# A change to a kernel

A Trainium2 kernel in raw Bass. Each change is traced through the code before it is run; then its result is given, and at the end why.

## The inputs

From the reference program:

~~~python
kernel_name = 'mk_macaron_d1_jaxref_r8_1dba58'
~~~

The reference program's inputs, by name, type and shape:

~~~text
L0_attn_x: float32 [8, 512, 128]
L0_attn_Wq: float32 [128, 128]
L0_attn_Wk: float32 [128, 128]
L0_attn_Wv: float32 [128, 128]
L0_attn_Wgamma: float32 [128, 16]
L0_attn_Wf1: float32 [128, 8]
L0_attn_Wf2: float32 [8, 128]
L0_attn_Wog1: float32 [128, 8]
L0_attn_Wog2: float32 [8, 128]
L0_attn_norm_w: float32 [128]
L0_attn_Wo: float32 [128, 128]
L0_ffn_router_w: float32 [128, 8]
L0_ffn_w1: float32 [8, 128, 512]
L0_ffn_w2: float32 [8, 512, 128]
L0_ffn_bias: float32 [1, 1, 128]
~~~

## The kernel

This version passes the check below. Parts that the changes do not touch are left out, as marked.

~~~python
from contextlib import ExitStack
import numpy as np
import concourse.bass as bass
from concourse import mybir
from concourse.alu_op_type import AluOpType as ALU
F32 = mybir.dt.float32
BF16 = mybir.dt.bfloat16
U32 = mybir.dt.uint32
ACT = mybir.ActivationFunctionType
AX = mybir.AxisListType.X
P = 128
D = 128
NB = 8
NT = 512
H, HD = 16, 8
T = NB * NT
NTILE = T // P
NG = NTILE // 4
E = 8
FF = 512
NF = FF // P
CAP = T // E
NJ = CAP // P
# ... lines 24 to 28 left out
COL = {}
# ... lines 30 to 35 left out
def constant_table():
    t = np.zeros((P, NCONST), np.float32)
    def put(name, a):
        lo, hi = COL[name]
# ... lines 40 to 58 left out
        self.eng, self.sem, self.base, self.n = eng, sem, 0, 0
# ... lines 60 to 80 left out
QT = NTILE // 4
NY = 8
SPLIT = NRUN - 2
# ... lines 84 to 88 left out
class Placed:
    def __init__(self, nc, ctx, name, sem):
        def sb(n, shape, dt=F32):
            return ctx.enter_context(nc.sbuf_tensor(f"{name}_{n}", shape, dt))
        self.shifted = sb("shifted", [P, NTILE, E])
        self.work = sb("work", [P, NTILE, E])
        self.rowmax = sb("rowmax", [P, RANKS, NTILE])
        self.order = sb("order", [P, RANKS, NTILE])
# ... lines 97 to 105 left out
        self.raised = sb("exponentials", [P, NTILE, E])
        self.top = sb("second_exponential", [P, NTILE])
        self.share = sb("share", [P, NTILE])
        self.hi = sb("hi", [P, RANKS, NTILE])
        self.lo = sb("lo", [P, RANKS, NTILE])
# ... lines 111 to 114 left out
        self.shift_known = sem("logits_shifted")
# ... lines 116 to 126 left out
def ffn(nc, g, name, w1, w2, out=None, load=None, weights=None, attended=False):
    with ExitStack() as ctx:
        def sb(n, shape, dt=F32):
            return ctx.enter_context(nc.sbuf_tensor(f"{name}_{n}", shape, dt))
        sem = g.ffn_sem
        R = Placed(nc, ctx, name, sem)
        xn = g.xnT[:, :, :].rearrange("p b (q d) -> p (b q) d", d=D)
        cols = sb("cols", [P, 2, 4 * P])
        stat_work = sb("stat_work", [P, 8, NTILE])
# ... lines 136 to 143 left out
        bank = [ctx.enter_context(nc.psum_tensor(f"{name}_bank{n}", [P, CAP], F32)) for n in range(8)]
        ps_in, ps_h, ps_y = bank[0:2], bank[2:6], bank[6:8]
        psT = bank[0:2]
        logits = bank[4][:, 0:NTILE * E].rearrange("p (t e) -> p t e", e=E)
# ... lines 148 to 155 left out
        rows_ready = sem("rows_normalised")
        transposed = sem("rows_transposed")
        cols_ready = sem("columns_copied")
        scored = sem("logits_done")
# ... lines 160 to 181 left out
        first = load is not None
        rows_last = [sem(f"rows_normalised_by_{e}") for e in ("gpsimd", "vector")]
        offsets_ready = sem("offsets_ready")
        projected = sem("last_projected")
        last_bank = [bank[n][:, :].rearrange("p (j e) -> p j e", j=2) for n in (2, 3, 6, 7)]
# ... lines 187 to 193 stand in the diff
        def rank_rows(eng, k, q):
            eng.dma_start(rows[:, quarter(q), :],
# ... lines 196 to 198 left out
        def _(sp):
            def load_weights(r):
                u = r % 4
                sp.dma_start(w1s[:, u, :], w1[r % E, :, :]).then_inc(w_loaded[u], 16)
                sp.dma_start(w2s[:, u, :, :], w2[r % E].rearrange("(b f) c -> f b c", b=NF)).then_inc(w_loaded[u], 16)
            def clear(dram, k, inc):
                half = T // 2
                for h in range(2):
                    lo = k * T + h * half
# ... lines 208 to 255 left out
        def _(pool):
            def dispatch(k, t):
                nc.gpsimd.indirect_dma_start(out=g.xe_dram, out_offset=bass.IndirectOffsetOnAxis(ap=R.slot[:, k, t:t + 1], axis=0),
                                             in_=xn[:, t, :], in_offset=None,
                                             bounds_check=RANKS * T - 1, oob_is_err=False).then_inc(dispatched[k], 16)
# ... lines 261 to 274 left out
            if attended:
                pool.wait_ge(offsets_ready, 1)
                for b in range(NB):
                    n, t = NB + b, 4 * b + 1
                    ins = nc.gpsimd.tensor_scalar(xn[:, t, :], g.x[:, t, :], g.x_scale[:, 0, n:n + 1], g.x_scale[:, 6, n:n + 1],
                                                  ALU.subtract, ALU.mult)
# ... lines 281 to 290 stand in the diff
                for t in range(QT * q, QT * (q + 1)):
                    dispatch(0, t)
# ... lines 293 to 299 left out
            for r in range(NRUN):
                if r % E == 0:
                    pool.wait_ge(R.put_known, r // E + 1)
                scatter(r)
        @block.tensor
        def _(pe):
            def project_last(m):
# ... lines 307 to 328 stand in the diff
                pe.wait_ge(R.chosen[0], q + 1)
                dst = place[0][:, q * QT * E:(q + 1) * QT * E]
                nc.tensor.matmul(dst, g.tri[:, :], R.first[:, q].rearrange("p e t -> p (e t)"), start=True, stop=False)
                for b in range(q):
                    before = R.first_sum[:, b, :, QT - 1:QT].broadcast_to([P, E, QT])
                    nc.tensor.matmul(dst.rearrange("p (e t) -> p e t", e=E), g.ones[:, :], before, start=False, stop=False)
                nc.tensor.matmul(dst, g.ones[:, :], R.first_sum[:, q].rearrange("p e t -> p (e t)"),
                                 start=False, stop=True).then_inc(R.placed[0], 1)
# ... lines 337 to 350 left out
                                           start=(t == 0), stop=(t == NTILE - 1))
                ins.then_inc(R.listed, 1)
# ... lines 353 to 359 stand in the diff
                for j in range(NJ):
                    ins = nc.tensor.transpose(ps_in[u][:, j * P:(j + 1) * P], xe[:, r % 4, j, :], g.c("ident"))
# ... lines 362 to 373 left out
            def down(r):
# ... lines 375 to 383 left out
                for j in range(NJ):
                    dst = ps_in[u] if r >= SPLIT and j >= NJ // 2 else ps_y[u]
# ... lines 386 to 391 left out
            def keep_clock(times, columns, unread):
                for _ in range(times):
                    nc.tensor.matmul(unread[:, 0:columns], g.c("ident"), g.const[:, 0:columns], start=True, stop=True)
            if first:
                pe.wait_ge(zeroed, 1)
                for _ in range(5):
                    nc.tensor.matmul(bank[6][:, :], xe[:, 0, 0, :], xe[:, 0, :, :].rearrange("p j d -> p (j d)"), start=True, stop=True)
                pe.wait_ge(g.consts_loaded, 2 * 16)
                pe.wait_ge(g.copied, 2)
# ... lines 401 to 418 stand in the diff
            keep_clock(15 if first else 38, CAP, bank[6])
            transpose_in(0)
# ... lines 421 to 431 left out
        def _(act):
            def tables():
# ... lines 434 to 436 left out
                nc.scalar.activation(in_psum["bias"], g.bias[:, :], ACT.Copy, scale=0.5).then_inc(tables_ready, 1)
            def normalise_quarter(q):
                act.wait_ge(offsets_ready, q)
                for t in range(QT * q, QT * (q + 1)):
                    ins = nc.scalar.activation(xn[:, t, :], g.x[:, t, :], ACT.Identity, bias=stat_work[:, 7, t:t + 1],
                                               scale=stat_work[:, 6, t:t + 1])
                    if t % 4 == 3:
                        ins.then_inc(rows_ready, 1)
            def root(q):
                act.wait_ge(var_ready, q + 1)
                nc.scalar.activation(stat_work[:, 4, quarter(q)], stat_work[:, 3, quarter(q)], ACT.Sqrt).then_inc(root_ready, 1)
            def root_of_last(n, w):
                act.wait_ge(var_ready, n)
                nc.scalar.activation(w[:, 4, last], w[:, 3, last], ACT.Sqrt).then_inc(root_ready, 1)
            def normalise(q):
# ... lines 452 to 456 left out
                ins.then_inc(rows_ready, 1)
            def columns(n):
                act.wait_ge(transposed, n + 1)
                if n >= 2:
                    act.wait_ge(scored, n - 1)
                nc.scalar.activation(cols[:, n % 2, :], psT[n % 2][:, :], ACT.Copy).then_inc(cols_ready, 1)
# ... lines 463 to 475 stand in the diff
                for src, dst in (("tri", g.tri), ("ones", g.ones)):
                    nc.scalar.activation(dst[:, :], g.c(src), ACT.Copy).then_inc(g.copied, 1)
                for q in range(4):
                    columns(2 * q)
                    columns(2 * q + 1)
                    if q < 3:
                        root(q + 1)
# ... lines 483 to 489 stand in the diff
            def row_numbers(k):
                act.wait_ge(R.block_known, k + 1)
                nc.scalar.activation(R.high[:, k, :, 2, :], R.high[:, k, :, 0, :], ACT.Copy, scale=g.c("part")).then_inc(R.rows_scaled, 1)
# ... lines 493 to 516 left out
        def _(dve):
            V = nc.vector
            norm = Chain(dve, step)
            route = Chain(dve, R.step)
            def wide(a, n):
                return a.rearrange("p (t o) -> p t o", o=1).broadcast_to([P, n, E])
            def ramp(n, c):
                return g.c(c).rearrange("p (o e) -> p o e", o=1).broadcast_to([P, n, E])
# ... lines 525 to 543 left out
            def choose_first(q):
                s, d, w = quarter(q), R.shifted[:, quarter(q), :], R.work[:, quarter(q), :]
                dve.wait_ge(scored, 2 * q + 2)
                route(V.tensor_reduce(R.rowmax[:, 0, s], logits[:, s, :], AX, ALU.max))
                V.tensor_tensor(d, logits[:, s, :], wide(R.rowmax[:, 0, s], QT), ALU.subtract).then_inc(R.shift_known, 1)
                dve.wait_ge(R.shift_known, q + 1)
                route(V.scalar_tensor_tensor(w, d, 0.0, ramp(QT, "tieorder"), ALU.is_equal, ALU.mult))
                route(V.tensor_reduce(R.order[:, 0, s], w, AX, ALU.max))
                route(V.tensor_tensor(R.first[:, q].rearrange("p e t -> p t e"), w, wide(R.order[:, 0, s], QT), ALU.is_equal))
                V.tensor_tensor_scan(R.first_sum[:, q].rearrange("p e t -> p (e t)"), g.c("eighth"),
                                     R.first[:, q].rearrange("p e t -> p (e t)"), 0.0, ALU.mult, ALU.add).then_inc(R.chosen[0], 1)
# ... lines 555 to 559 left out
            def attend_last():
                for m in range(4):
                    dve.wait_ge(projected, m + 1)
                    for j in range(2):
                        ins = V.bn_stats(g.out_stats[:, 3 * NB + 2 * m + j, :], last_bank[m][:, j, D:2 * D])
                ins.then_inc(measured, 1)
# ... lines 566 to 571 stand in the diff
                                                 g.x[:, t, :], ALU.mult, ALU.add)
                ins.then_inc(summed_in, 1)
                dve.wait_ge(summed_in, 1)
# ... lines 575 to 578 left out
                variance_of_stats(nc, dve, norm, g.stats[:, last, :], g.x_scale[:, :, last], var_ready)
            def normalise_last():
                scale_of_variance(nc, dve, norm, g.x_scale[:, :, last], root_ready, 2)
                for b in range(NB):
                    n, t = 3 * NB + b, 4 * b + 3
# ... lines 584 to 609 stand in the diff
            def slots(k, s):
                route(V.scalar_tensor_tensor(R.base[:, k, s], R.order[:, k, s], -float(CAP), R.pos[:, k, s], ALU.mult, ALU.add))
                route(V.tensor_scalar(R.over[:, k, s], R.pos[:, k, s], float(CAP), float(EMPTY), ALU.is_ge, ALU.mult))
                V.scalar_tensor_tensor(R.slot[:, k, s], R.base[:, k, s], float(T + k * T), R.over[:, k, s],
                                       ALU.add, ALU.add).then_inc(R.slots_known[k], 1)
# ... lines 615 to 621 left out
            def choose_second():
# ... lines 623 to 627 left out
                else:
                    dve.wait_ge(R.shift_known, 4)
# ... lines 630 to 634 left out
                route(V.tensor_tensor(w, w, ramp(NTILE, "tieorder"), ALU.mult))
# ... lines 636 to 639 left out
            def place_all(k):
                dve.wait_ge(R.placed[k], 1)
                choice = (first_all, R.second[:, :, :])[k]
                route(V.tensor_tensor(R.place[:, :], place[k], choice.rearrange("p e t -> p (e t)"), ALU.mult))
                route(V.tensor_reduce(R.pos[:, k, :], R.place[:, :].rearrange("p (e t) -> p t e", e=E), AX, ALU.add))
                slots(k, slice(0, NTILE))
# ... lines 646 to 656 left out
            def slot_blocks():
                lo, hi, pos = R.lo[:, :, :], R.hi[:, :, :], R.pos[:, :, :]
# ... lines 659 to 680 left out
            def put_list(k):
# ... lines 682 to 685 left out
                V.scalar_tensor_tensor(f[:, k, 1], f[:, k, 1], float(P), f[:, k, 2], ALU.mult, ALU.add).then_inc(R.list_step, 1)
                dve.wait_ge(R.list_step, 3 * k + 2)
                V.scalar_tensor_tensor(f[:, k, 0], f[:, k, 0], -float(EMPTY), f[:, k, 1], ALU.mult, ALU.add).then_inc(R.list_step, 1)
                dve.wait_ge(R.list_step, 3 * k + 3)
                V.tensor_scalar(put[:, k * NBLK:(k + 1) * NBLK], f[:, k, 0], float(EMPTY + k * T), None,
                                ALU.add).then_inc(R.put_known, 1)
# ... lines 692 to 702 left out
            def copy_out(r):
                dve.wait_ge(down_done, r + 1)
                if r >= NY:
                    dve.wait_ge(scattered[r % NY], scattered_earlier + NJ * 16 * (r // NY))
                V.tensor_copy(y[:, r % NY, :, :], ps_y[r % 2][:, :].rearrange("p (j d) -> p j d", j=NJ)).then_inc(y_ready, 1)
            def add_bias(q):
                xq = g.x[:, quarter(q), :]
                V.tensor_tensor(xq, xq, in_psum["bias"].rearrange("p (o d) -> p o d", o=1).broadcast_to([P, QT, D]),
                                ALU.add).then_inc(added, 1)
            def add_first(q):
                dve.wait_ge(rows_scaled, q + 1)
                dve.wait_ge(added, q + 1)
                V.tensor_tensor(g.x[:, quarter(q), :], g.x[:, quarter(q), :], rows[:, quarter(q), :], ALU.add).then_inc(first_added, 1)
            def weighted_last(q):
# ... lines 717 to 721 left out
                some = slice(QT * q + QT // 2, QT * (q + 1))
                V.tensor_tensor(g.x[:, some, :], g.x[:, some, :], rows[:, some, :], ALU.add).then_inc(summed, 1)
            if first:
                V.memset(g.W.f2, 0.0).then_inc(g.padding_zeroed, 1)
                V.memset(g.W.og2, 0.0).then_inc(g.padding_zeroed, 1)
# ... lines 727 to 737 stand in the diff
                normalise(0)
                statistics(1)
# ... lines 740 to 787 left out
BT = 64
NBK = NT // BT
NCH = BT // C
GR = NB * NCH
HALF = NCH // 2
# ... lines 793 to 795 left out
def attention_core(nc, g, W):
    with ExitStack() as ctx:
        def sb(n, shape, dt=F32):
            return ctx.enter_context(nc.sbuf_tensor(f"att_{n}", shape, dt))
        def ps(n, shape):
            return ctx.enter_context(nc.psum_tensor(f"att_{n}", shape, F32))
        def sem(n):
            return ctx.enter_context(nc.semaphore(f"att_{n}"))
# ... lines 804 to 814 left out
        X = sb("X", blk)
        YF = sb("Y_and_decay", [P, 2, GR, C + 1])
        tmpx = sb("solve_term_x", [P, GR, C - 1])
        tmpy = sb("solve_term_y", [P, GR, C - 1])
        tmpo = sb("output_term", [P, 2, GR, C - 1])
        ZO = sb("ZO", [P, 3, 2, GR, C])
        Kbar = sb("K_bar", two)
        decay = sb("decay", two)
        xnT = g.xnT
        nrows = sb("normalised", [P, 2, NB, D])
        stat_work = sb("stat_work", [P, 8, NTILE])
# ... lines 826 to 831 left out
        p2 = [ps(f"ps_stage2_{n}", cols512) for n in range(2)]
        pc = [ps(f"ps_u{n}", [P, HD, NB, 2 * C]) for n in range(2)]
        po = ps("ps_o", [P, NB, BT])
        S = ps("ps_states", [P, SLOTS, HD, NB])
# ... lines 836 to 841 left out
        rows_ready = sem("rows_normalised")
        turned = sem("rows_transposed")
        cols_ready = sem("columns_copied")
# ... lines 845 to 854 left out
        act2 = sem("stage2_read_by_scalar")
# ... lines 856 to 890 left out
        o_scaled = sem("output_scales_ready")
        proj_scaled = sem("projection_scaled")
# ... lines 893 to 898 stand in the diff
        K1 = {n: m + 1 for m, n in enumerate(("k", "q", "norm", "gamma", "f", "kinv"))}
        A1 = {n: m + 1 for m, n in enumerate(("k", "q", "norm", "gamma", "f"))}
        K2 = {n: m + 1 for m, n in enumerate(("v", "pa13", "pa2", "pb2", "pb0", "pb13", "og"))}
        A2 = {n: m + 1 for m, n in enumerate(("pa13", "pa2", "pb2", "pb0", "pb13", "og"))}
        Xps = p2[0][:, :].rearrange("p (g t) -> p g t", t=C)
        fill_bank = [p1[0]] * 8 + [p1[0], p1[1]] * 2
        def flat(t):
            return t.rearrange("p a b -> p (a b)")
        def fill(n):
            return fill_bank[n][:, :].rearrange("p (j e) -> p j e", j=2)
        def fills_at(i, c):
            if i == NBK - 2:
                return c // 2 if c >= 0 and c % 2 == 0 else None
            return 7 + c if i == NBK - 1 and 1 <= c <= 4 else None
# ... lines 913 to 927 left out
        def act2_count(j, n):
            return len(A2) * j + A2[n]
        def grid(t):
            return t.rearrange("p (b n) t -> p b n t", b=NB)
        def chunk(t, c, width):
            part = grid(t)[:, :, c, :]
# ... lines 934 to 951 left out
        def _(pe):
            hs = g.c("headsum")
            def mm(out, w, x, start=True, stop=True):
                return nc.tensor.matmul(out, w, x, start=start, stop=stop, skip_group_check=not (start and stop))
# ... lines 956 to 959 left out
                nc.tensor.transpose(flat_pc[0:2 * HD, 0:D], W.low, g.c("ident")).then_inc(lowT_turned, 1)
# ... lines 961 to 973 left out
                    ins = nc.tensor.transpose(turn_bank[n][:, P * j:P * (j + 1)], nrows[:, (n // 2) % 2, 4 * (n % 2) + j, :], g.c("ident"))
# ... lines 975 to 992 left out
            def gamma_pass(b):
                pe.wait_ge(act1, act1_count(b, "norm"))
                project(p1[0], P, W.gamma, b).then_inc(pass1, 1)
            def f_pass(b):
                pe.wait_ge(act1, act1_count(b, "q"))
                if b:
                    pe.wait_ge(act2, act2_count(b - 1, "pb0"))
                project(p1[1], P, W.f, b).then_inc(pass1, 1)
# ... lines 1001 to 1007 left out
            def v_pass(j):
                if j == 0:
                    pe.wait_ge(cols_ready, 4)
# ... lines 1011 to 1017 stand in the diff
                pe.wait_ge(pa_ready, j + 1)
                mm(p2[1][:, 0:3 * GR], hs, flat(pa[1][:, :, :]))
                mm(p2[1][:, 3 * GR:4 * GR], hs, flat(pa[3][:, :, :])).then_inc(pass2, 1)
            def pa2_pass(j):
                if j == 0:
                    pe.wait_ge(act1, act1_count(0, "f"))
                elif j == 1:
                    pe.wait_ge(act2, act2_count(0, "og"))
                elif exists(j + 1):
                    pe.wait_ge(act1, act1_count(j + 1, "q"))
                else:
                    pe.wait_ge(act2, act2_count(j - 1, "og"))
                mm(p1[1][:, 0:2 * GR], hs, flat(pa[2][:, :, :])).then_inc(pass2, 1)
            def pb2_pass(j):
                pe.wait_ge(act2, act2_count(j, "pa13"))
                pe.wait_ge(pb_ready, j + 1)
                mm(p2[1][:, 0:2 * GR], hs, flat(pb[2][:, :, :])).then_inc(pass2, 1)
            def pb0_pass(j):
                pe.wait_ge(act2, act2_count(j, "pa2"))
# ... lines 1037 to 1083 left out
            def keep_clock(columns):
                mm(p2[0][:, 0:columns], hs, g.c("collect")[:, 0:columns])
# ... lines 1086 to 1091 left out
            for i in range(-2, NBK):
                j, b = i + 1, i + 2
                for c in range(NCH):
# ... lines 1095 to 1101 left out
                    if exists(b):
# ... lines 1103 to 1128 left out
                        if i == 1 and c in (10, 12):
                            turn(6 if c == 10 else 7)
                        if c == 15:
# ... lines 1132 to 1141 stand in the diff
                        if c == 3 + late(i, "a"):
                            pa2_pass(j)
                        if c == 4 + late(i, "b"):
# ... lines 1145 to 1156 left out
        def _(act):
            def function(fn, out, bank, b, n):
                act.wait_ge(pass1, pass1_count(b, n))
                nc.scalar.activation(out, bank, fn).then_inc(act1, 1)
            def spread_out(dst, bank, lo, d, sign=1.0):
                n = C - d
                src = bank[:, lo:lo + n * GR].rearrange("p (g t) -> p g t", g=GR)
                last = d + (n - 1) * (C + 1) + 1
                return nc.scalar.activation(dst[:, :, d:last:C + 1], src, ACT.Copy, scale=sign)
            def x_to_bank(i, n):
# ... lines 1167 to 1172 left out
                lo = 2 * C * (n % 4)
# ... lines 1174 to 1191 left out
            def normalise(q):
# ... lines 1193 to 1199 left out
                ins.then_inc(rows_ready, 1)
            def columns(n):
                act.wait_ge(turned, n + 1)
                q, lo = n // 2, 4 * (n % 2)
                nc.scalar.activation(xnT[:, lo:lo + 4, P * q:P * (q + 1)], turn_bank[n].rearrange("p (b t) -> p b t", b=4),
                                     ACT.Copy).then_inc(cols_ready, 1)
            def halves(j):
                act.wait_ge(X_solved, j + 1)
                wait(act, ZO_ready, j)
                nc.scalar.activation(flat(X[:, :, :]), p2[0][:, :], ACT.Copy).then_inc(X_copied, 1)
                for h in range(2):
                    wait(act, x_stored[h], 16 * j)
                    src = grid(Xps)[:, :, HALF * h:HALF * (h + 1), :]
# ... lines 1213 to 1218 stand in the diff
                act.wait_ge(o_var, n)
                nc.scalar.activation(g.out_scale[:, 4, s], g.out_scale[:, 3, s], ACT.Sqrt).then_inc(o_root, 1)
            flat_pc = pc[1][:, :, :, :].rearrange("p v b t -> p (v b t)")
            act.wait_ge(lowT_turned, 1)
            nc.scalar.activation(W.lowT, flat_pc[0:2 * HD, 0:D], ACT.Copy).then_inc(lowT_ready, 1)
            act.wait_ge(full_done, 1)
            nc.scalar.activation(W.f, flat_pc[:, D:2 * D], ACT.Copy)
            nc.scalar.activation(W.og, flat_pc[:, 2 * D:3 * D], ACT.Copy).then_inc(full_ready, 1)
# ... lines 1227 to 1229 left out
            for i in range(-2, NBK):
                j, b = i + 1, i + 2
                for c in range(NCH):
# ... lines 1233 to 1273 left out
                    if exists(j):
# ... lines 1275 to 1292 left out
                        if c == 6 + late(i, "b"):
                            act.wait_ge(pass2, pass2_count(j, "pb2"))
                            wait(act, ZO_ready, j)
                            spread_out(B, p2[1], 0, 2).then_inc(act2, 1)
                            act.wait_ge(pass2, pass2_count(j, "pb0"))
                            spread_out(B, p1[1], 0, 0).then_inc(act2, 1)
                        if c == 7 + late(i, "b"):
                            act.wait_ge(pass2, pass2_count(j, "pb13"))
                            spread_out(B, p2[1], 0, 1)
                            spread_out(B, p2[1], 3 * GR, 3).then_inc(act2, 1)
                            act.wait_ge(decay_done, j + 1)
                            nc.scalar.activation(YF[:, j % 2, :, C:C + 1], decay[:, j % 2, :, C - 1:C], ACT.Copy).then_inc(end_decay_ready, 1)
                        if c == 13:
# ... lines 1306 to 1311 stand in the diff
                        output_root(1, slice(0, 2 * NB))
                    if i == NBK - 1 and c == 9:
                        output_root(2, slice(2 * NB, 3 * NB))
            act.wait_ge(x_var, 1)
            nc.scalar.activation(g.x_scale[:, 4, 0:3 * NB], g.x_scale[:, 3, 0:3 * NB], ACT.Sqrt).then_inc(g.x_root, 1)
        @block.gpsimd
        def _(pool):
            G = nc.gpsimd
            link = Chain(pool, pool_step)
            def products_a(j, u):
# ... lines 1322 to 1324 left out
                if j:
                    pool.wait_ge(pass2, pass2_count(j - 1, "pb13"))
# ... lines 1327 to 1331 left out
                for d in range(1, C):
                    last = G.tensor_tensor(pa[d][:, :, :], a[:, u, :, d:C], kd[d], ALU.mult)
# ... lines 1334 to 1344 left out
            def products_b(j, u):
                kd = [k[:, u]] + [t[:, :, :] for t in kds[1:]]
                pool.wait_ge(act1, act1_count(j, "q"))
                for d in range(C):
                    last = G.tensor_tensor(pb[d][:, :, :], q[:, u, :, d:C], kd[d], ALU.mult)
# ... lines 1350 to 1361 left out
            def outputs(j, u, steps):
# ... lines 1363 to 1370 left out
                for s in steps:
                    n = C - s
                    for h in range(2):
# ... lines 1374 to 1376 left out
                        last = G.tensor_tensor((ZO[:, z, h] if s == 0 else tmpo[:, h, :, 0:n]), x, b4[:, :, s, s:C], ALU.mult)
                    if s:
                        link(last)
                        last = G.tensor_tensor(ZO[:, z, :, :, s:C], ZO[:, z, :, :, s:C], tmpo[:, :, :, 0:n], ALU.add)
# ... lines 1381 to 1422 left out
        def _(dve):
# ... lines 1424 to 1459 left out
            def form_E2(n):
# ... lines 1461 to 1466 left out
                lo = C * (c % HALF)
# ... lines 1468 to 1499 left out
            def normalise_first():
                for n in range(NB):
                    ins = V.tensor_scalar(nrows[:, 0, n, :], g.x[:, 4 * n, :], stat_work[:, 0, n:n + 1], stat_work[:, 6, n:n + 1],
                                          ALU.subtract, ALU.mult)
                ins.then_inc(rows_ready, 1)
            def offsets(quarters):
# ... lines 1506 to 1511 stand in the diff
                for j in range(2):
                    ins = V.bn_stats(g.out_stats[:, NB * q + 2 * m + j, :], fill(n)[:, j, D:2 * D])
                ins.then_inc(o_measured, 1)
            def output_variance(lo, hi, part):
                s = slice(NB * lo, NB * hi)
                if part == 0:
                    dve.wait_ge(o_measured, 4 * hi)
                variance_of_stats(nc, dve, link, g.out_stats[:, s, :], g.out_scale[:, :, s], o_var, part)
            def output_scales(n, lo, hi, part):
                s = slice(NB * lo, NB * hi)
                last = scale_of_variance(nc, dve, link, g.out_scale[:, :, s], o_root, n, part)
                if part == 1:
                    last.then_inc(o_scaled, 1)
# ... lines 1525 to 1550 left out
            for i in range(-2, NBK):
                j, b = i + 1, i + 2
                for c in range(NCH):
# ... lines 1554 to 1560 left out
                    if exists(b):
# ... lines 1562 to 1575 left out
                        if c == 15:
                            if i == -2:
                                add_rank(3)
# ... lines 1579 to 1584 stand in the diff
                        if c in (0, 1):
                            output_variance(0, 2, c)
                        if 2 <= c <= 5:
# ... lines 1588 to 1610 left out
def variance_of_stats(nc, dve, link, stats, w, var_ready, part=None):
    V = nc.vector
# ... lines 1613 to 1623 left out
def scale_of_variance(nc, dve, link, w, root_ready, times=1, part=None):
    V = nc.vector
# ... lines 1626 to 1631 left out
    if part != 0:
        link(V.reciprocal(scale, root))
        last = V.tensor_scalar(scale, scale, 2.0, None, ALU.mult)
# ... lines 1635 to 1637 left out
def load_attention_weights(g, sp, Wq, Wk, Wv, Wgamma, Wf1, Wf2, Wog1, Wog2, norm_w, Wo):
    W = g.W
    for dst, src in ((W.q, Wq), (W.k, Wk), (W.v, Wv), (W.gamma_small, Wgamma), (W.low[:, 0:HD], Wf1),
                     (W.low[:, HD:2 * HD], Wog1), (W.wo, Wo), (W.norm, norm_w.rearrange("(p o) -> p o", o=1))):
# ... lines 1642 to 1645 left out
def spread_attention_weights(nc, g, dve):
    W, V = g.W, nc.vector
# ... lines 1648 to 1651 left out
    V.tensor_copy(W.out[:, D:2 * D], g.c("ident")).then_inc(g.weights_made, 1)
    dve.wait_ge(g.weights_made, 3)
def macaron_kernel(nc, x, Wq, Wk, Wv, Wgamma, Wf1, Wf2, Wog1, Wog2, norm_w, Wo, router_w, w1, w2, bias, consts, out):
    g = Shared()
    with ExitStack() as ctx:
        def sb(n, shape, dt=F32):
            return ctx.enter_context(nc.sbuf_tensor(n, shape, dt))
        g.x = sb("x_tokens", [P, NTILE, D])
# ... lines 1660 to 1663 left out
        g.router = sb("router", [P, E])
        g.bias = sb("half_bias", [P, D])
        g.stats = sb("statistics", [P, NTILE, 6])
        g.oT = sb("gated_outputs", [P, NB, NT])
        g.projected = g.oT[:, :, :].rearrange("p n (j d) -> p (n j) d", d=D)
        g.out_scale = sb("output_scales", [P, 8, NTILE])
        g.out_stats = sb("output_statistics", [P, NTILE, 6])
        g.x_scale = sb("sum_scales", [P, 8, NTILE])
        g.xnT = sb("xnT", [P, NB, NT])
        W = g.W = Shared()
        W.q, W.k, W.v, W.gamma, W.wo = (sb(f"weight_{n}", [P, D])[:, :] for n in ("q", "k", "v", "gamma", "out_weighted"))
        W.gamma_small, W.norm = sb("weight_gamma_small", [P, H])[:, :], sb("weight_norm", [P, 1])[:, :]
        W.low = sb("weight_low", [P, 2 * HD])[:, :]
        W.f2, W.og2 = (sb(f"weight_{n}", [2 * HD, D])[:, :] for n in ("f2", "og2"))
# ... lines 1678 to 1683 stand in the diff
        g.y_dram = nc.dram_tensor("expert_outputs", [RANKS * T, D], F32, kind="Internal").ap()
        g.x_spread = [nc.dram_tensor(f"spread_columns{h}", [P, NB * HALF * C], F32, kind="Internal").ap() for h in range(2)]
        out_tiles = out.rearrange("b (n p) d -> (b n) p d", p=P)
        def sem(n):
            return ctx.enter_context(nc.semaphore(n))
# ... lines 1689 to 1696 left out
        g.padding_zeroed = sem("padding_zeroed")
        g.weights_loaded = sem("attention_weights_loaded")
# ... lines 1699 to 1704 stand in the diff
                ffn_sems[n] = sem(f"ffn_{n}")
            return ffn_sems[n]
# ... lines 1707 to 1730 left out
~~~

## The check

Each version is built for the chip and then run in the instruction-level simulator with its race detector on. The run must end, and the outputs must be finite and agree with the reference within bounds. A version can fail by a data race, a semaphore race, a deadlock, NaN or inf, wrong values, a read of memory that it has not written, or a refusal by the build. The simulator fills memory that was never written with NaN and refuses most reads of bytes that still belong to an earlier tile. The race detector takes semaphore waits and drains, with what follows from them, as order. Queue order serves between TensorE's matmuls and transposes, except in the row-tile case below; on another engine it does not order a compute instruction's write after an earlier compute instruction's read, whatever the distance. It also counts as data races, when nothing orders them, two engines on one PSUM bank and 32-partition quadrant, reads included; two matmuls from different row tiles of one tiling mode into one bank and quadrant; and two Pool instructions in which different Q7 cores both read or both write the same 16 partitions, the cores being counted from each operand's start partition. A wait on an engine's compute instruction covers its earlier compute instructions. Most reads of SBUF or PSUM bytes last written under another tensor's name are refused, padding included.

## Change 1, to the kernel above

~~~diff
--- before.py
+++ after.py
@@ -187,7 +187,7 @@
         first_all = R.first[:, :, :, :].rearrange("p q e t -> p (q e t)").rearrange("p (e t) -> p e t", e=E)
         first_all_sum = R.first_sum[:, :, :, :].rearrange("p q e t -> p (q e t)").rearrange("p (e t) -> p e t", e=E)
         last = slice(3 * NB, 4 * NB)
-        logits_last = bank[3][:, 0:NTILE * E].rearrange("p (t e) -> p t e", e=E)
+        scores_last = bank[5][:, 0:NB * E].rearrange("p (b e) -> p b e", e=E)
         block = ctx.enter_context(nc.Block(no_gpsimd_drain=first))
         def quarter(q):
             return slice(QT * q, QT * (q + 1))
@@ -281,10 +281,12 @@
                 ins.then_inc(rows_last[0], 1)
                 pool.wait_ge(rows_last[0], 1)
                 pool.wait_ge(rows_ready, 2)
-                pool.wait_ge(rows_last[1], 1)
                 pool.wait_ge(R.slots_known[0], 1)
-                for t in range(NTILE):
-                    dispatch(0, t)
+                for q in range(4):
+                    if q == 3:
+                        pool.wait_ge(rows_last[1], 1)
+                    for b in range(NB):
+                        dispatch(0, 4 * b + q)
             for q in range(0 if attended else 4):
                 pool.wait_ge(rows_ready, 2 * q + 2)
                 pool.wait_ge(R.slots_known[0], q + 1)
@@ -307,22 +309,21 @@
                 for j in range(2):
                     ins = nc.tensor.matmul(last_bank[m][:, j, :], g.oT[:, 2 * m + j, 3 * P:4 * P], g.W.out, start=True, stop=True)
                 ins.then_inc(projected, 1)
-            def tile(n, j):
-                return 4 * (4 * (n % 2) + j) + n // 2 if attended else 4 * n + j
+            def score_last():
+                for b in range(NB):
+                    ins = nc.tensor.matmul(scores_last[:, b, :], g.oT[:, b, 3 * P:4 * P], g.W.out_router, start=True, stop=True)
+                ins.then_inc(scored, 1)
             def transposes(n):
-                if attended:
-                    pe.wait_ge(*((rows_ready, 1), (rows_last[0], 1), (rows_ready, 2), (rows_last[1], 1))[n // 2])
-                else:
-                    pe.wait_ge(rows_ready, n + 1)
+                pe.wait_ge(rows_ready, n + 1)
                 if n >= 2:
                     pe.wait_ge(cols_ready, n - 1)
                 for j in range(4):
-                    ins = nc.tensor.transpose(psT[n % 2][:, j * P:(j + 1) * P], xn[:, tile(n, j), :], g.c("ident"))
+                    ins = nc.tensor.transpose(psT[n % 2][:, j * P:(j + 1) * P], xn[:, 4 * n + j, :], g.c("ident"))
                 ins.then_inc(transposed, 1)
             def score(n):
                 pe.wait_ge(cols_ready, n + 1)
                 for j in range(4):
-                    ins = nc.tensor.matmul((logits_last if attended and n >= 6 else logits)[:, tile(n, j), :], cols[:, n % 2, j * P:(j + 1) * P], g.router[:, :],
+                    ins = nc.tensor.matmul(logits[:, 4 * n + j, :], cols[:, n % 2, j * P:(j + 1) * P], g.router[:, :],
                                            start=True, stop=True)
                 ins.then_inc(scored, 1)
             def places_first(q):
@@ -353,7 +354,7 @@
             def transpose_in(r):
                 u = r % 2
                 pe.wait_ge(xe_loaded[r % 4], 16 * (r // 4) + 16)
-                if r == 0:
+                if r == 0 and not attended:
                     pe.wait_ge(cols_ready, NG)
                 if r >= 2:
                     pe.wait_ge(xT_ready, r - 1)
@@ -401,18 +402,14 @@
             if attended:
                 for m in range(4):
                     project_last(m)
-                keep_clock(1, 256, bank[5])
-            for q in range(4):
+                score_last()
+                keep_clock(4, CAP, bank[0])
+            for q in range(0 if attended else 4):
                 transposes(2 * q)
                 transposes(2 * q + 1)
-                if attended and q < 3:
-                    keep_clock(1, 256, bank[5])
                 score(2 * q)
-                if attended and q < 3:
-                    keep_clock(1, 128, bank[5])
                 score(2 * q + 1)
-                if not attended:
-                    places_first(q)
+                places_first(q)
             if attended:
                 places_all(0)
             places_all(1)
@@ -463,13 +460,9 @@
             if attended:
                 normalise(0)
                 root_of_last(1, g.out_scale)
-                for n in range(4):
-                    columns(n)
                 normalise(2)
                 root_of_last(2, g.x_scale)
                 tables()
-                for n in range(4, NG):
-                    columns(n)
             else:
                 root(0)
                 act.wait_ge(g.consts_loaded, 2 * 16)
@@ -483,7 +476,7 @@
                         normalise_quarter(q + 1)
                     if q == 1:
                         tables()
-            act.wait_ge(R.shift_known, 2 if attended else 4)
+            act.wait_ge(R.shift_known, 1 if attended else 4)
             nc.scalar.activation(R.raised[:, :, :], R.shifted[:, :, :], ACT.Exp).then_inc(R.exp_ready, 1)
             act.wait_ge(R.chosen[1], 1)
             nc.scalar.activation(R.top[:, :], R.rowmax[:, 1, :], ACT.Exp).then_inc(R.exp_ready, 1)
@@ -566,6 +559,7 @@
                 dve.wait_ge(measured, 1)
                 variance_of_stats(nc, dve, norm, g.out_stats[:, last, :], g.out_scale[:, :, last], var_ready)
                 scale_of_variance(nc, dve, norm, g.out_scale[:, :, last], root_ready, 1)
+            def sum_last():
                 for b in range(NB):
                     t, n = 4 * b + 3, 3 * NB + b
                     ins = V.scalar_tensor_tensor(g.x[:, t, :], last_bank[b // 2][:, b % 2, 0:D], g.out_scale[:, 6, n:n + 1],
@@ -584,26 +578,29 @@
                     ins = V.tensor_scalar(xn[:, t, :], g.x[:, t, :], g.x_scale[:, 0, n:n + 1], g.x_scale[:, 6, n:n + 1],
                                           ALU.subtract, ALU.mult)
                 ins.then_inc(rows_last[1], 1)
-            def choose_by_time(lo, hi):
-                n = hi - lo
-                def some(a):
-                    return a.rearrange("p (b q) e -> p b q e", q=4)[:, :, lo:hi, :]
-                def column(a):
-                    return a.rearrange("p (b q) -> p b q", q=4)[:, :, lo:hi]
+            def by_time_spread(a):
+                return a.rearrange("p (q b) -> p b q", q=4).rearrange("p b (q o) -> p b q o", o=1).broadcast_to([P, NB, 4, E])
+            def complete_scores():
+                dve.wait_ge(scored, 1)
+                dve.wait_ge(g.scores_kept, 3)
+                own = g.scores[:, last, :]
+                route(V.tensor_tensor(R.raised[:, 0:NB, :], scores_last,
+                                      g.out_scale[:, 6, last].rearrange("p (b o) -> p b o", o=1).broadcast_to([P, NB, E]), ALU.mult))
+                route(V.tensor_tensor(own, own, R.raised[:, 0:NB, :], ALU.add))
+            def choose_by_time():
                 def spread(a):
-                    return column(a).rearrange("p b (q o) -> p b q o", o=1).broadcast_to([P, NB, n, E])
-                ties = g.c("tieorder").rearrange("p (b q e) -> p b q e", b=1, q=1).broadcast_to([P, NB, n, E])
-                d, w = some(R.shifted[:, :, :]), some(R.work[:, :, :])
-                scores = some(logits_last if lo == 3 else logits)
-                dve.wait_ge(scored, 2 * hi)
-                route(V.tensor_reduce(column(R.rowmax[:, 0, :]), scores, AX, ALU.max))
-                V.tensor_tensor(d, scores, spread(R.rowmax[:, 0, :]), ALU.subtract).then_inc(R.shift_known, 1)
-                dve.wait_ge(R.shift_known, 1 if lo == 0 else 2)
-                route(V.tensor_scalar(w, d, 0.0, None, ALU.is_equal))
-                route(V.tensor_tensor(w, w, ties, ALU.mult))
-                route(V.tensor_reduce(column(R.order[:, 0, :]), w, AX, ALU.max))
-                dst = first_all.rearrange("p e (b q) -> p b q e", q=4)[:, :, lo:hi, :]
-                route(V.tensor_tensor(dst, w, spread(R.order[:, 0, :]), ALU.is_equal))
+                    return a.rearrange("p (b q o) -> p b q o", q=4, o=1).broadcast_to([P, NB, 4, E])
+                scores = g.scores[:, :, :].rearrange("p (q b) e -> p b q e", q=4)
+                d, w = (a[:, :, :].rearrange("p (b q) e -> p b q e", q=4) for a in (R.shifted, R.work))
+                route(V.tensor_reduce(R.rowmax[:, 0, :].rearrange("p (b q) -> p b q", q=4), scores, AX, ALU.max))
+                route(V.tensor_tensor(d, scores, spread(R.rowmax[:, 0, :]), ALU.subtract))
+                route(V.scalar_tensor_tensor(R.work[:, :, :], R.shifted[:, :, :], 0.0, ramp(NTILE, "tieorder"), ALU.is_equal, ALU.mult))
+                route(V.tensor_reduce(R.order[:, 0, :], R.work[:, :, :], AX, ALU.max))
+                route(V.tensor_tensor(first_all.rearrange("p e t -> p t e"), R.work[:, :, :], wide(R.order[:, 0, :], NTILE), ALU.is_equal))
+            def scale_shifted():
+                d = R.shifted[:, :, :].rearrange("p (b q) e -> p b q e", q=4)
+                V.tensor_tensor(d, d, by_time_spread(g.x_scale[:, 6, :]), ALU.mult).then_inc(R.shift_known, 1)
+                dve.wait_ge(R.shift_known, 1)
             def running_first():
                 V.tensor_tensor_scan(first_all_sum.rearrange("p e t -> p (e t)"), g.c("segment"),
                                      first_all.rearrange("p e t -> p (e t)"), 0.0, ALU.mult, ALU.add).then_inc(R.chosen[0], 1)
@@ -727,11 +724,13 @@
             if attended:
                 offsets_of_earlier()
                 attend_last()
+                complete_scores()
+                choose_by_time()
+                running_first()
+                sum_last()
+                place_all(0)
                 normalise_last()
-                choose_by_time(0, 3)
-                choose_by_time(3, 4)
-                running_first()
-                place_all(0)
+                scale_shifted()
             else:
                 statistics(0)
                 variance(0)
@@ -893,6 +892,11 @@
         x_added = sem("attention_added")
         x_measured = sem("sums_measured")
         x_var = sem("sum_variance_ready")
+        router_passed = sem("output_router_products")
+        router_kept = sem("output_router_copied")
+        x_scored = sem("inputs_scored")
+        o_scored = sem("outputs_scored")
+        o_weighted = sem("output_scores_scaled")
         block = ctx.enter_context(nc.Block(no_gpsimd_drain=True))
         flat_po = po[:, :, :].rearrange("p b t -> p (b t)")
         turn_bank = [p1[0], p1[1], p2[0], p2[1], flat_po, flat_po, p2[1], p2[1]]
@@ -1011,7 +1015,31 @@
                 wait(pe, halved, 2 * j)
                 wait(pe, X_copied, j)
                 project(p2[0], P, W.v, j).then_inc(pass2, 1)
+            def turn_output_weights():
+                pe.wait_ge(act2, act2_count(NBK - 2, "pb13"))
+                nc.tensor.transpose(p2[1][:, 256:256 + D], W.out[:, 0:D], g.c("ident")).then_inc(router_passed, 1)
+            def route_outputs():
+                pe.wait_ge(router_kept, 1)
+                mm(p2[1][:, 384:384 + E], W.out_turned, g.router[:, :]).then_inc(router_passed, 1)
+            def score_inputs(tiles):
+                pe.wait_ge(cols_ready, 8)
+                if tiles[0] == 2 * NB:
+                    pe.wait_ge(act2, act2_count(NBK - 1, "pb13"))
+                for n in tiles:
+                    lo = E * (n % (2 * NB))
+                    ins = mm(p2[1][:, lo:lo + E], xnT[:, n % NB, P * (n // NB):P * (n // NB + 1)], g.router[:, :])
+                if tiles[-1] % (2 * NB) == 2 * NB - 1:
+                    ins.then_inc(x_scored, 1)
+            def score_outputs(tiles):
+                pe.wait_ge(g.scores_kept, 2)
+                for n in tiles:
+                    ins = mm(p2[1][:, E * n:E * (n + 1)], g.oT[:, n % NB, P * (n // NB):P * (n // NB + 1)], W.out_router)
+                if tiles[-1] == 3 * NB - 1:
+                    ins.then_inc(o_scored, 1)
             def pa13_pass(j):
+                if j == NBK - 1:
+                    pe.wait_ge(g.scores_kept, 1)
+                    pe.wait_ge(router_kept, 2)
                 pe.wait_ge(cols_ready, 4 if j < 3 else 8)
                 if j:
                     pe.wait_ge(act2, act2_count(j - 1, "pb13"))
@@ -1132,10 +1160,24 @@
                             v_pass(b)
                     if fills_at(i, c) is not None:
                         project_out(fills_at(i, c))
+                    if i == NBK - 3:
+                        if c == 8:
+                            turn_output_weights()
+                        if c in (8, 11, 12, 14):
+                            lo = 4 * (8, 11, 12, 14).index(c)
+                            score_inputs(range(lo, lo + 4))
+                        if c == 14:
+                            route_outputs()
+                    if i == NBK - 2 and c in (9, 11, 13, 15):
+                        lo = 2 * NB + 2 * (c - 9)
+                        score_inputs(range(lo, lo + 4))
                     if i == NBK - 1:
                         if c == 0:
                             pe.wait_ge(X_copied, NBK)
-                        keep_clock(BT * 4 if fills_at(i, c) is None else BT)
+                        if 5 <= c < 11:
+                            score_outputs(range(4 * (c - 5), 4 * (c - 4)))
+                        else:
+                            keep_clock(BT * 4 if fills_at(i, c) is None else BT)
                     if exists(j):
                         if c == 2 + late(i, "a"):
                             pa13_pass(j)
@@ -1213,6 +1255,7 @@
                     nc.scalar.activation(Xc[:, h].rearrange("p b (n t) -> p b n t", t=C), src, ACT.Copy).then_inc(halved, 1)
             def keep_projection(n):
                 q, m = n // 4, n % 4
+                act.wait_ge(x_scored, 1 if q < 2 else 2)
                 act.wait_ge(o_measured, n + 1)
                 nc.scalar.activation(xnT[:, 2 * m:2 * m + 2, P * q:P * (q + 1)], fill(n)[:, :, 0:D], ACT.Copy).then_inc(proj_kept, 1)
             def output_root(n, s):
@@ -1306,6 +1349,12 @@
                             act.wait_ge(pass2, pass2_count(j, "og"))
                             wait(act, o_ready, j - 2)
                             nc.scalar.activation(flat(gate[:, j % 3]), p1[1][:, :], ACT.Sigmoid).then_inc(act2, 1)
+                    if i == NBK - 3 and c == 9:
+                        act.wait_ge(router_passed, 1)
+                        nc.scalar.activation(W.out_turned, p2[1][:, 256:256 + D], ACT.Copy).then_inc(router_kept, 1)
+                    if i == NBK - 3 and c == 15:
+                        act.wait_ge(router_passed, 2)
+                        nc.scalar.activation(W.out_router, p2[1][:, 384:384 + E], ACT.Copy).then_inc(router_kept, 1)
                     if fills_at(i, c - 1) is not None:
                         keep_projection(fills_at(i, c - 1))
                     if i == NBK - 1 and c == 1:
@@ -1506,6 +1555,26 @@
                 s = slice(NB * quarters[0], NB * (quarters[-1] + 1))
                 V.scalar_tensor_tensor(stat_work[:, 7, s], stat_work[:, 0, s], -1.0, stat_work[:, 6, s], ALU.mult, ALU.mult
                                        ).then_inc(scaled, 1)
+            def keep_input_scores(m):
+                s = slice(2 * NB * m, 2 * NB * (m + 1))
+                dve.wait_ge(x_scored, m + 1)
+                dve.wait_ge(router_kept, 2)
+                V.scalar_tensor_tensor(g.scores[:, s, :], p2[1][:, 0:2 * NB * E].rearrange("p (n e) -> p n e", e=E), 0.5,
+                                       stat_work[:, 4, s].rearrange("p (n o) -> p n o", o=1).broadcast_to([P, 2 * NB, E]),
+                                       ALU.mult, ALU.mult).then_inc(g.scores_kept, 1)
+            def add_output_scores(part):
+                s = slice(0, 3 * NB)
+                own = flat(tmpx[:, :, :])[:, 0:3 * NB * E].rearrange("p (n e) -> p n e", e=E)
+                if part == 0:
+                    dve.wait_ge(o_scored, 1)
+                    dve.wait_ge(o_scaled, 2)
+                    V.tensor_tensor(own, p2[1][:, 0:3 * NB * E].rearrange("p (n e) -> p n e", e=E),
+                                    g.out_scale[:, 6, s].rearrange("p (n o) -> p n o", o=1).broadcast_to([P, 3 * NB, E]),
+                                    ALU.mult).then_inc(o_weighted, 1)
+                else:
+                    dve.wait_ge(o_weighted, 1)
+                    dve.wait_ge(g.scores_kept, 2)
+                    V.tensor_tensor(g.scores[:, s, :], g.scores[:, s, :], own, ALU.add).then_inc(g.scores_kept, 1)
             def measure_projection(n):
                 dve.wait_ge(projected, n + 1)
                 q, m = n // 4, n % 4
@@ -1579,6 +1648,10 @@
                                 statistics(3, (2, 3))
                     if exists(i - 1) and c == 12:
                         add_O(i - 1)
+                    if i >= NBK - 2 and c == 0:
+                        keep_input_scores(i - (NBK - 2))
+                    if i == NBK - 1 and c in (12, 13):
+                        add_output_scores(c - 12)
                     if i == NBK - 2 and c % 2 == 1:
                         measure_projection(c // 2)
                     if i == NBK - 1:
@@ -1678,6 +1751,8 @@
         W.out = sb("weight_out", [P, 2 * D])[:, :]
         W.lowT = sb("weight_low_transposed", [2 * HD, D])[:, :]
         W.f, W.og = (sb(f"weight_{n}", [P, D])[:, :] for n in ("f", "og"))
+        W.out_turned, W.out_router = W.k, W.q[:, 0:E]
+        g.scores = sb("scores", [P, NTILE, E])
         g.weight = sb("rank_weight", [P, RANKS, NTILE])
         g.router_in, g.bias_in = router_w, bias
         g.xe_dram = nc.dram_tensor("dispatched_rows", [RANKS * T, D], F32, kind="Internal").ap()
@@ -1699,6 +1774,7 @@
         g.weights_made = sem("attention_weights_made")
         g.columns_summed = sem("output_weight_columns_summed")
         g.x_root = sem("sum_root_ready")
+        g.scores_kept = sem("scores_kept")
         ffn_sems = {}
         def ffn_sem(n):
             if n not in ffn_sems:
~~~

### Trace

1. Hunks in order.
- `logits_last` (bank 3) becomes `scores_last`, bank 5, columns 0:64.
- Pool dispatches by quarter, tile `4*b + q`, with `rows_last[1]` awaited only at q = 3.
- PE drops the attended transposes and scores. `score_last` adds eight matmuls and one `scored` increment.
- `transpose_in(0)` loses its `cols_ready` wait when attended. Bank 0 gets four clock matmuls.
- ACT loses `columns` when attended. The Exp waits for `shift_known` 1.
- DVE: `sum_last` is split from `attend_last`; `complete_scores`, a one-pass `choose_by_time` and `scale_shifted` are new; the order changes.
- Attention: five semaphores, new PE, ACT and DVE work on `p2[1]`, reuse of `W.k`, `W.q` and `tmpx`, and the tensor `g.scores` [P, 32, 8] with `scores_kept`.

2. Semaphore totals. `scores_kept` rises in `keep_input_scores(0)`, in `keep_input_scores(1)` and in part 1 of `add_output_scores`, so the total is 3. The waits are 1 (`pa13_pass(7)`), 2 (`score_outputs` and part 1) and 3 (`complete_scores`). `x_scored` rises for tile 15 and tile 31 (`tiles[-1] % 16 == 15`), total 2. `router_passed` and `router_kept` both end at 2. `scored` is 1 in the attended block and awaited at 1. `R.shift_known` rises once, and ACT and DVE wait for 1. The counts agree. The start of `choose_second` is left out; its printed `else` waits for 4.

3. `p2[1]` at i = 5, j = 6. `turn_output_weights` waits for `act2_count(NBK - 2, "pb13")`, that is j = 6, whose spreads ACT issues at c = 7 plus any lateness. The transpose fills columns 256:384. Scores of tiles 0 to 15 fill columns 0:128 and the router product 384:392, so columns are disjoint. Each matmul starts and stops its own group, so the bank's cleared bits lose no partial sum.

4. Can the ACT copy of `p2[1][:, 256:256 + D]` at c = 9 meet PE writes of the same bank? PE issues scores at c = 8 directly after the transpose, then at 11, 12 and 14. Printed waits: ACT needs `router_passed` 1, PE needs `router_kept` 1 only in `route_outputs` at c = 14. The Trainium skill's PSUM page counts any two engines on one bank and quadrant as a collision, disjoint columns included. An ordering must therefore come from the chunk recurrence: an ACT wait on a PE step after the c = 8 scores, and a PE wait at c = 10 or 11 on ACT work after the copy. Those lines (1095 to 1128 and 1233 to 1292) are left out. The gap at 9 and 10 fits such an ordering, but the printed lines do not prove it. This stays open.

5. The second router copy. ACT at c = 15 waits for `router_passed` 2 and reads 384:392. At i = 6, `pa13_pass(7)` waits for `scores_kept` 1 and `router_kept` 2, and DVE's `keep_input_scores(0)` waits for `router_kept` 2 before reading the bank. So ACT's read, DVE's read and PE's next write are in order. It closes.

6. Second half of the inputs. At i = 6, c = 9, 11, 13, 15 give `lo` 16, 20, 24, 28. The first call waits for pb13 of j = 7, after ACT's last spread. The columns wrap to 0:128. DVE reads after `x_scored` 2, and `score_outputs` overwrites only after `scores_kept` 2. At c = 5 it covers tiles 0 to 3, at c = 10 tiles 20 to 23, where `o_scored` rises. `project_out(11)` is issued at c = 4, so the third quarter of `g.oT` has already been waited for on PE.

7. Is `xnT` overwritten before it is scored? `keep_projection(n)` writes quarter `n // 4` and waits for `x_scored` 1 for quarters 0 and 1, which are tiles 0 to 15, and 2 for quarter 2, tiles 16 to 23. Closed by that wait.

8. Reuse of weights. `W.k` is written after the transpose at c = 8, `W.q[:, 0:8]` after the product at c = 14. At i = 5, b = 7 is the last block. TensorE matmuls complete in program order, so k and q projections issued before those points have finished. Their exact c is left out. `route_outputs` reads `W.k` after `router_kept` 1, and `score_outputs` reads `W.q` on PE after the `router_kept` 2 wait in `pa13_pass(7)`.

9. `add_output_scores` at c = 12 waits for `o_scaled` 2. The root for the third quarter is issued by ACT at c = 9; the DVE call that scales it is left out. Were it after c = 12, DVE would block itself. The temporary needs 192 floats and `tmpx` gives 128 × 3 = 384. Part 1 waits for `o_weighted` and `scores_kept` 2. One PSUM input per instruction, so the operands are legal.

10. Attended DVE order. `complete_scores` adds the last quarter's scaled product into `g.scores[:, 24:32]` after `scores_kept` 3. It borrows `R.raised`; ACT writes that only after `shift_known` 1, which DVE raises later. Indices: `(q b)` in `g.scores` against `(b q)` in `rowmax`, so tile 4b + q reads 8q + b, correct. `by_time_spread` maps `x_scale` the same way. Maximum and ties survive a positive scale, and `scale_shifted` restores the logit differences before Exp.

11. Does PE placement now overlap `sum_last`? `running_first` releases `places_all(0)` while DVE still reads banks 2, 3, 6, 7. The bank of `place[0]` is left out; if it were one of these four, the pair would collide. The former `keep_clock(1, 256, bank[5])` hints at bank 5 but does not settle it. `tables()` may now also run beside `places_all(0)`. In the first block `tables()` runs at q == 1 beside `places_first`, and the detector takes the same pair there, so those banks differ provided both blocks share the definition.

12. Pool dispatch. Quarter 0 and 2 rows are covered by `rows_ready` 2, quarter 1 by `rows_last[0]`, quarter 3 by `rows_last[1]`. `slots_known[0]` precedes `normalise_last` on DVE, so there is no cycle. `transpose_in(0)` reuses bank 0 after PE's own clock matmuls, which queue order covers.

13. Values. The input part is centred x times the router, with `0.5 * stat_work[:, 4]` undoing a scale of 2 over the root. The output part is `oT` times `W.out` times router and subtracts no row mean. That is exact only if the router's columns sum to zero or the projection is centred, and the lines that would show this are left out. It is a third open risk, giving wrong routing if it fails.

14. Weighing. Counts, indices, operand legality and lifetimes of the new names close. `g.scores` adds 1 KiB per partition. Open are the c = 9 copy in bank `p2[1]`, the place bank and the row mean, none shown to fail. The riskiest new access is the ACT read of `p2[1]`; its reuse by later stages is closed by `pe.wait_ge(router_kept, 2)`, its neighbours only by the unseen recurrence. A pass is the more likely outcome, with a PSUM bank race next and wrong values after it.

Verdict before the run: it passes the check (chance of passing: 60 in 100).

### Result

The version failed with a data race.

~~~text
RaceCondition: Single-core race (core 0)
WRITE(x_tokens) without proper synchronization with prior op READ(x_tokens) which is Pool instruction #429, but this WRITE is only synchronized with Pool instructions through #427.
Prior Instruction I-6144 :  PL TensorScalarPtr wait:S[ffn_offsets_ready]>=1 out=[dt.float32@xnT_set+128:[[4096, 128], [1, 128]]] in=[dt.float32@x_tokens_set+128:[[4096, 128], [1, 128]], dt.float32@sum_scales_set+8:[[256, 128], [1, 1]], dt.float32@sum_scales_set+200:[[256, 128], [1, 1]]] op0=AluOpType.subtract reverse0=False op1=AluOpType.mult reverse1=False apply_transpose=False is_tensor_scalar_addr=False is_scalar_tensor_tensor=False is_tensor_tensor_scan=False negate_second_output=False 
Current Instruction I-7655 : DVE TensorTensor out=[dt.float32@x_tokens_set:[[4096, 128], [1, 1024]]] in=[dt.float32@x_tokens_set:[[4096, 128], [1, 1024]], dt.float32@second_bank7_set+352:[[512, 128], [0, 8], [1, 128]]] op=AluOpType.add  update:S[ffn_bias_added]++1
~~~

## Trying a fix

The message sets Pool #429, a `tensor_scalar` that reads tile 1 of `x_tokens` after `offsets_ready` 1, against the DVE add in `add_bias` that writes tiles 0 to 7. DVE has Pool order only through #427. Before the change, Pool's eight reads raised `rows_last[0]`, `transposes` waited for it, and DVE waited for `scored` in `choose_by_time`. The change deletes the attended transposes and their `rows_last[0]` wait; `scored` 1 now comes from `score_last`, which needs nothing from Pool. ACT's reads of tiles 4b and 4b + 2 stay covered: `normalise_last` waits for `root_ready` 2, raised after `normalise(2)`. A repair must order DVE's bias add after Pool's tiles 4b + 1. `add_bias` is the first unsafe writer, so a wait there leaves routing unheld and covers every quarter.

~~~diff
--- before.py
+++ after.py
@@ -704,4 +704,6 @@
                 V.tensor_copy(y[:, r % NY, :, :], ps_y[r % 2][:, :].rearrange("p (j d) -> p j d", j=NJ)).then_inc(y_ready, 1)
             def add_bias(q):
+                if attended:
+                    dve.wait_ge(rows_last[0], 1)
                 xq = g.x[:, quarter(q), :]
                 V.tensor_tensor(xq, xq, in_psum["bias"].rearrange("p (o d) -> p o d", o=1).broadcast_to([P, QT, D]),
~~~

`rows_last[0]` rises on Pool's last read of the eight tiles, so its wait covers #429 and the others for all four quarters. Pool reaches that increment after `offsets_ready` 1, which DVE supplies much earlier, so no cycle should arise, and the count of 1 matches. The remaining risk is a fault hidden behind this one: a PSUM pair in left-out lines or wrong routing values from the new score algebra. Chance of passing: 77 in 100.

The patched version passed the check.

The run confirms that the order after `rows_last[0]` closes the reported pair and that no other fault stops the check; the patched version was not run on a chip. The patch cures the fault and keeps the whole change. It gives up overlap of the bias add, and of the DVE work queued behind it, with Pool's eight normalises. That `add_bias` is "the first unsafe writer" and that `normalise_last` waits for `root_ready` 2 both lean on left-out lines.

## Why change 1 failed

The deciding rule is the check's: a write needs an order, by semaphore waits or drains and what follows from them, after another engine's earlier read of the same bytes. Before the change that order was indirect: the counts of `scored` for the transposed rows, awaited in `choose_by_time(0, 3)`, held DVE behind Pool. The Trainium skill's architecture page calls unsynchronised engines on one memory a real hazard, so a chip could normalise tile 1 with the bias already added; not run.

The trace in hindsight. No step visited the write in `add_bias`, `V.tensor_tensor(xq, xq, ...)`. Step 12 checked `rows_ready` and `rows_last[0]` only for dispatch, which reads `xn`, and step 2 only matched the counts of increments to the waits. Neither asked which later writes of `g.x` the deleted `pe.wait_ge(*((rows_ready, 1), (rows_last[0], 1), ...` had ordered through `scored`. Tracing that wait to DVE, then listing DVE's writes of `g.x`, reaches `add_bias`.

Step 11's inference that the banks differ is weaker than it reads: besides the shared definition it names, it needs the left-out lines of `tables()` to hold no wait that orders it against `places_first`. The old attended block adds no evidence, since `tables()` stood ahead of `columns(4)` on ACT there, hence before placement. The open risks of steps 4, 11 and 13 lie in lines that the patched version keeps, and it passed; that settles them for this check only, not for a chip. The prediction of a pass rested on leaving the removed chain unfollowed.

To carry over. When a change deletes work on one engine whose waits stood between a second engine's accesses and a third engine, follow each deleted wait through the semaphores raised after it to the third engine's later accesses of the same bytes. Where either side writes, find the wait or drain that now orders them.
